# A change to a kernel

A Trainium2 kernel in raw Bass. Each change is traced through the code before it is run; then its result is given, and at the end why.

## The inputs

The reference program's inputs, by name, type and shape:

~~~text
x: float32 [16, 64, 256]
ctx_2048: float32 [16, 64, 256]
g_xattn: float32 [1]
g_ffn: float32 [1]
L0_xattn_ln_w: float32 [256]
L0_xattn_ln_b: float32 [256]
L0_xattn_wq: float32 [2048, 256]
L0_xattn_wq_scale: float32 []
L0_xattn_q_in_scale: float32 [256]
L0_xattn_wqx: float32 [2048, 256]
L0_xattn_wqx_scale: float32 []
L0_xattn_qx_in_scale: float32 [256]
L0_xattn_wk: float32 [1024, 256]
L0_xattn_wk_scale: float32 []
L0_xattn_k_in_scale: float32 [256]
L0_xattn_wv: float32 [1024, 256]
L0_xattn_wv_scale: float32 []
L0_xattn_v_in_scale: float32 [256]
L0_xattn_w_kv_x: float32 [2048, 256]
L0_xattn_qln_w: float32 [128]
L0_xattn_qln_b: float32 [128]
L0_xattn_kln_w: float32 [128]
L0_xattn_kln_b: float32 [128]
L0_xattn_qxln_w: float32 [128]
L0_xattn_qxln_b: float32 [128]
L0_xattn_kxln_w: float32 [128]
L0_xattn_kxln_b: float32 [128]
L0_xattn_wproj: float32 [256, 4096]
L0_xattn_proj_w_scale: float32 []
L0_xattn_proj_in_scale: float32 []
L0_xattn_proj_smooth: float32 [4096]
L0_ffn_router_w: float32 [16, 256]
L0_ffn_router_bias: float32 [16]
L0_ffn_Wu: float32 [16, 256, 128]
L0_ffn_Wg: float32 [16, 256, 128]
L0_ffn_Wd: float32 [16, 128, 256]
L0_ffn_Su: float32 [1, 256, 256]
L0_ffn_Sg: float32 [1, 256, 256]
L0_ffn_Sd: float32 [1, 256, 256]
~~~

## The kernel

This version passes the check below. Parts that the changes do not touch are left out, as marked.

~~~python
from contextlib import ExitStack
import numpy as np
import concourse.bass as bass
from concourse import mybir
F32 = mybir.dt.float32
F16 = mybir.dt.float16
BF16 = mybir.dt.bfloat16
U16 = mybir.dt.uint16
U32 = mybir.dt.uint32
ALU = mybir.AluOpType
ACT = mybir.ActivationFunctionType
AX = mybir.AxisListType
P = 128
NB, S, H = 16, 64, 256
TOK = NB * S
NT = TOK // P
HC = H // P
D = 128
NH, G = 16, 8
NE, TOPK, FE = 16, 2, 128
NSH = 2
NX = NE + NSH
EPS = 1e-5
FP8_MAX = 448.0
SCORE_SCALE = 1.0 / float(np.sqrt(D))
WKV_SCALE = 64.0
BR = P // 2
NSTEP = TOK // BR
NROWV = 2 * NE + NSTEP + 8
CAP = TOK
SLOTS = NE * CAP
NBLK = 48
NPAIR = NBLK // 4
ROW = H + 1
WE = 3 * H
TOPG = [(0, 6), (6, 7), (7, 8)]
POSG = [(0, 6), (6, 8)]
# ... lines 38 to 43 stand in the diff
for _name, _w in (("lnw", HC), ("lnb", HC), ("in_k", HC), ("in_q", HC), ("in_v", HC), ("in_qx", HC),
                  ("qw", 1), ("kw", 1), ("qxw", 1), ("kxw", 1), ("qb", 1), ("kb", 1), ("qxb", 1), ("kxb", 1),
                  ("smooth", 2 * NH), ("s_q", 1), ("s_k", 1), ("s_qx", 1), ("s_v", 1),
                  ("s_proj", 1), ("s_pin", 1), ("g_x", 1), ("g_f", 1)):
    COL[_name] = (_n, _n + _w)
    _n += _w
NCOL = _n
BANKS = [("k", 0), ("q", 0), ("q", 1), ("v", 0),
         ("k", 1), ("q", 2), ("q", 3), ("v", 1),
         ("kx", 0), ("qx", 0), ("qx", 1), ("vx", 0),
         ("kx", 1), ("qx", 2), ("qx", 3), ("vx", 1)]
XORDER = ("k", "q", "v", "qx")
FOLDS = [(kind, b, c) for group in (BANKS[0:4], BANKS[4:8], BANKS[8:12], BANKS[12:16])
         for kind, b in group for c in range(2)]
NFOLD = len(FOLDS) // 4
BY_POOL = [5, 7, 9, 11]
ON_PE = [0]
for _kind, _b, _c in FOLDS:
    ON_PE.append(ON_PE[-1] + (_kind != "vx"))
def ge(eng, sem, value):
# ... lines 64 to 68 left out
def shared_tile(u):
    return u if u < FIRST else u - NPAIR if u >= FIRST + NPAIR else None
# ... lines 71 to 74 left out
def scattered_back(s):
    return 32 * (s // 3 + 1)
# ... lines 77 to 86 left out
def build(nc, x, cols, rowc, ident, cen, tri, slot, ctxT, wkvN, wqN, wkN, wvN, wqxN, wpT, rwT, wffn, out):
    ctx = ExitStack()
    with ctx:
# ... lines 90 to 93 left out
        def sem(name):
            return ctx.enter_context(nc.semaphore(name))
        NU = 4
# ... lines 97 to 100 left out
        probT_ps = bank("probT_ps")
        score_ps = bank("score_ps")
        pv_both = ctx.enter_context(nc.psum_tensor("pv_ps", [P, 1024], F32))
        pv_ps = [pv_both[:, 0:512], pv_both[:, 512:1024]]
        out_ps = bank("out_ps")
        wide_ps = [score_ps, out_ps]
        xs = sb("xs", [P, NT * H], F32)
        colv = sb("colv", [P, NCOL], F32)
        rowv = sb("rowv", [P, NROWV], F32)
        idf = sb("idf", [P, P], F32)
# ... lines 111 to 129 left out
        xT = sb("xT", [P, HC, TOK], F32)
        xin = sb("xin", [P, XW], BF16)
        qT = sb("qT", [P, 2, 8, P], F32)
# ... lines 133 to 143 left out
        wraw = {"q": vv[:, :, :].rearrange("p a t -> p (a t)").bitcast(BF16),
                "qx": arena[:, 4096:8192].bitcast(BF16),
                "k": kT[:, :, :, :].rearrange("p a h t -> p (a h t)").bitcast(BF16),
                "v": qT[:, 0, :, :].rearrange("p h t -> p (h t)").bitcast(BF16)}
# ... lines 148 to 173 left out
        gate = sb("gate", [P, 3], F32)
# ... lines 175 to 181 left out
            at[0] += n
            assert at[0] <= 22528
            return room[:, at[0] - n:at[0]]
        wall = carve(NX * WE)
        zrow_late = carve((NT - HOME) * TOPK * ROW).rearrange("p (t k r) -> p t k r", k=TOPK, r=ROW)
        zrow_first = wkv_stage[:, 0:HOME * TOPK * ROW].rearrange("p (t k r) -> p t k r", k=TOPK, r=ROW)
        zrow = [zrow_first, zrow_late]
        sil = [carve(256) for _ in range(2)]
        hid = [carve(256) for _ in range(2)]
        zTb = [carve(512).rearrange("p (b c t) -> p b c t", b=2, c=HC) for _ in range(2)]
        zb = [carve(2 * ROW).rearrange("p (b r) -> p b r", b=2) for _ in range(3)]
        yb = [carve(512).rearrange("p (b d) -> p b d", b=2) for _ in range(3)]
        logits = carve(NT * NE).rearrange("p (t e) -> p t e", t=NT)
        biased = carve(NT * NE).rearrange("p (t e) -> p t e", t=NT)
        expd = carve(NT * NE).rearrange("p (t e) -> p t e", t=NT)
        onehot = carve(NT * TOPK * NE).rearrange("p (t k e) -> p t k e", t=NT, k=TOPK)
        picked = carve(NT * TOPK * NE).rearrange("p (t k e) -> p t k e", t=NT, k=TOPK)
        square = carve(NE * NE).rearrange("p (e f) -> p e f", f=NE)
        zT = xT
# ... lines 201 to 206 stand in the diff
        trih = sb("trih", [P, P], F16)
        oneh = sb("oneh", [P, P], F16)
        slots = sb("slots", [P, NT * TOPK], U32)
        fill = sb("fill", [P, ROW], F32)
        chosen = sb("chosen", [P, NT, NE], F16)
        m8 = sb("m8", [P, NT, 8], F32)
        i8 = sb("i8", [P, NT, 8], U32)
        i8f = sb("i8f", [P, NT, 8], F32)
        rmax = sb("rmax", [P, NT], F32)
        rsum = sb("rsum", [P, NT], F32)
        etop = sb("etop", [P, NT, TOPK], F32)
        rank = sb("rank", [P, NT, TOPK], F32)
        coef = sb("coef", [P, NT, TOPK], F32)
        pos = sb("pos", [P, NT, TOPK], U32)
        count = sb("count", [P, NE], F32)
        nblk = sb("nblk", [P, NE], F32)
        lastb = sb("lastb", [P, NE], F32)
        below = sb("below", [P, 2, 4, NE], F32)
        upto = sb("upto", [P, NE, NE], F16)
# ... lines 226 to 228 left out
        bslot = sb("bslot", [P, 2 * NPAIR], U32)
        zbuf = nc.dram_tensor("zbuf", [SLOTS + P, ROW], F32).ap()
        ybuf = nc.dram_tensor("ybuf", [TOPK * TOK, H], F32).ap()
        def fold_bank(j):
            if j >= NFOLD or j in (4, 5):
                return pv_ps[j % 2]
            return (headT_ps, probT_ps)[j % 2]
# ... lines 236 to 333 left out
        rexp_done = sem("rexp_done")
        mask_done = sem("mask_done")
        rank_done = sem("rank_done")
        pos_done = sem("pos_done")
        scattered = sem("scattered")
        table_done = sem("table_done")
        zb_ld = [sem(f"zb_ld{i}") for i in range(3)]
        idx_done = sem("idx_done")
        zbT_done = sem("zbT_done")
        zbT_evac = sem("zbT_evac")
        up_done = sem("up_done")
        silu_done = sem("silu_done")
        hid_done = sem("hid_done")
        down_done = sem("down_done")
        hidT_done = sem("hidT_done")
        wfix_dve = sem("wfix_dve")
        wfix_act = sem("wfix_act")
        hidT_evac = sem("hidT_evac")
        out_done = sem("out_done")
# ... lines 353 to 358 stand in the diff
        zbT_ps = [out_ps, pv_ps[1]]
        hidT_ps = [proj_ps[1], probT_ps]
        route_ps = proj_ps[1][:, 0:NT * NE].rearrange("p (t e) -> p t e", e=NE)
        count_ps = proj_ps[1][:, NT * NE:(NT + 1) * NE]
        ZBANKS = [(proj_ps[0], 0, 2), (proj_ps[1], 2, 4), (proj_ps[0], 4, 6), (proj_ps[0], 6, 7), (out_ps, 7, 8)]
        def row_of(t, k):
            return zrow[0][:, t, k, :] if t < HOME else zrow[1][:, t - HOME, k, :]
        def logits_of(t0, t1):
# ... lines 367 to 372 stand in the diff
            for half in range(2):
                sp.dma_start(xs[:, half * NHT * H:(half + 1) * NHT * H].rearrange("p (t d) -> p t d", t=NHT),
                             x[half * NHT * P:(half + 1) * NHT * P, :].rearrange("(t p) d -> p t d", p=P))\
                  .then_inc(ld_x[half], 16)
            sp.wait_ge(ld_w["k"], 16)
            sp.dma_start(ctx_st.rearrange("p (c t) -> p c t", c=HC),
                         ctxT.rearrange("(c p) t -> p c t", p=P)).then_inc(ld_ctx, 16)
            sp.wait_ge(ld_w["q"], 16)
            sp.dma_start(wkv_st, wkvN).then_inc(ld_wkv, 16)
            sp.wait_ge(ld_wp, 16)
            sp.wait_ge(fill_ready, 1)
            sp.dma_start(zbuf.rearrange("(r p) w -> p r w", p=P),
                         fill[:, :].unsqueeze(1).to_broadcast([P, SLOTS // P + 1, ROW])).then_inc(fill_done, 16)
            sp.wait_ge(proj_done, 4 * NU * NT)
            for i in range(5):
                part = slice(0, NSH * WE) if i == 0 else slice((4 * i - 2) * WE, (4 * i + 2) * WE)
                sp.dma_start(wall[:, part], wffn[:, part]).then_inc(ld_we[i], 16)
            sp.wait_ge(table_done, 1)
            base = several(mybir.EngineType.SP, bbase[0:1, 0:3], SLOTS)
            sp.wait_ge(fill_done, 16)
            sp.wait_ge(scattered, 16 * NT * TOPK)
            for s in range(NPAIR):
                if s >= 3:
                    sp.wait_ge(zbT_done, s - 2)
                    sp.wait_ge(idx_done, s - 2)
                for q in range(3):
                    half, b = place(q)
                    sp.dma_start(zb[s % 3][half, b, :], zbuf[bass.ds(base[q], BR), :]).then_inc(zb_ld[s % 3], 16)
                if s + 1 < NPAIR:
# ... lines 402 to 412 stand in the diff
        def _(gp):
            for k, w in (("k", wkN), ("q", wqN), ("v", wvN), ("qx", wqxN)):
                gp.dma_start(wraw[k].rearrange("p h i -> p (h i)"), w).then_inc(ld_w[k], 16)
            def load_output_weights():
                gp.wait_ge(ld_wkv, 16)
                gp.dma_start(wp[:, :, :], wpT.rearrange("(h p) o -> p h o", p=P)).then_inc(ld_wp, 16)
            def inputs_over_scale(T):
                gp.wait_ge(xT_evac, 4)
                ge(gp, xgrid_done, T)
                gp.tensor_tensor(xin[:, :].rearrange("p (j c t) -> p j c t", j=4, c=HC),
                                 xT[:, :, bass.ds(T * P, P)].unsqueeze(1).to_broadcast([P, 4, HC, P]),
                                 sinv[:, :].rearrange("p (j c) -> p j c", j=4).unsqueeze(3)
                                 .to_broadcast([P, 4, HC, P]), ALU.mult).then_inc(xin_done, 1)
            for i, j in enumerate(BY_POOL):
                _, _, (high, low) = fold_source(j)
                gp.wait_ge(fold_hi, j + 1)
                gp.tensor_copy(high, fold_full[i % 2]).then_inc(fold_cast, 1)
                gp.wait_ge(fold_cast, i + 1)
                gp.tensor_tensor(low, fold_full[i % 2], high, ALU.subtract).then_inc(fold_pool, 1)
# ... lines 432 to 449 left out
            def variance(n, x):
# ... lines 451 to 454 left out
                gp.tensor_tensor(vw[:, :], va[:, :], newt[:, 0, :], ALU.mult).then_inc(achain, 1)
            def coefficients(n):
                gp.wait_ge(achain, n + 1)
                gp.wait_ge(root_done, n + 1)
                chained(nchain, gp.tensor_tensor(nw[:, 0, :], vw[:, :], r0[:, :], ALU.mult), 3 * n + 1)
                chained(nchain, gp.tensor_tensor(nw[:, 1, :], nw[:, 0, :], r0[:, :], ALU.mult), 3 * n + 2)
# ... lines 461 to 464 left out
                gp.tensor_tensor(cw[:, :], nw[:, 0, :], r0[:, :], ALU.mult).then_inc(coef_done, 1)
            def norm_bank(n, c, i):
                r = raw[c % 2][i].rearrange("p (h d) -> p h d", d=D)
                gp.wait_ge(coef_done, n + 1)
                gp.tensor_tensor(r, r, cw[:, 4 * i:4 * i + 4].unsqueeze(2).to_broadcast([P, 4, D]), ALU.mult)\
                  .then_inc((norm0_done, norm1_done, norm2_done)[i], 1)
            def normalise(w, s):
                gp.wait_ge(rinv_done, w + 1)
                ge(gp, probT_done, w - 1)
                gp.tensor_tensor(probn[s].rearrange("p (g t) -> p g t", t=S),
                                 prob[s].rearrange("p (g t) -> p g t", t=S),
                                 rinv[:, s, :].unsqueeze(2).to_broadcast([P, 8, S]),
                                 ALU.mult).then_inc(probn_done, 1)
# ... lines 478 to 500 left out
            def scatter(g):
# ... lines 502 to 505 left out
                for t in range(*POSG[g]):
                    for k in range(TOPK):
# ... lines 508 to 524 left out
            for s in range(NPAIR):
                gp.wait_ge(out_done, FIRST + s + 1)
                gp.wait_ge(idx_done, s + 1)
                for b in range(2):
                    gp.indirect_dma_start(ybuf, bass.IndirectOffsetOnAxis(bslot[:, 2 * s + b:2 * s + b + 1], 0),
                                          yb[s % 3][:, b, :], None, bounds_check=TOPK * TOK - 1,
                                          oob_is_err=False).then_inc(y_out[s % 3], 16)
        @block.scalar
        def _(act):
            act.dma_start(colv[:, :], cols).then_inc(ld_cols, 16)
            act.dma_start(idf[:, :], ident).then_inc(ld_small, 16)
# ... lines 536 to 538 left out
            act.dma_start(slots[:, :], slot).then_inc(ld_route, 16)
# ... lines 540 to 544 left out
            def root(n, src, mid, dst):
# ... lines 546 to 548 left out
                act.activation(dst, mid, ACT.Exp, scale=-0.5).then_inc(ln_root, 1)
            act.wait_ge(ld_small, 32)
            act.activation(cenb[:, :], cenf[:, :], ACT.Copy)
            act.activation(idb0[:, :], idf[:, :], ACT.Copy).then_inc(cen_done, 1)
            act.wait_ge(prep_done, 1)
            root(0, tw[:, 0, :], tw[:, 1, :], tw[:, 2, :])
            def fold_high(j):
# ... lines 556 to 559 left out
                src, scale, (dst, _) = fold_source(j)
                if j in BY_POOL:
                    i = BY_POOL.index(j)
                    ge(act, fold_pool, i - 1)
                    dst = fold_full[i % 2]
                act.activation(dst, src, ACT.Copy, scale=scale).then_inc(fold_hi, 1)
# ... lines 566 to 568 left out
            for c in range(HC):
                act.activation(xT[:, c, 0:P], proj_ps[1][:, c * P:(c + 1) * P], ACT.Identity,
                               scale=col("lnw", c), bias=col("lnb", c)).then_inc(xT0_evac, 1)
            def inputs_out(half):
                o = P if half == 0 else 0
                for c in range(HC):
                    act.wait_ge(xT_done, HC * half + c + 1)
                    act.activation(xT[:, c, half * 512 + o:half * 512 + 512], wide_ps[c][:, o:512], ACT.Identity,
                                   scale=col("lnw", c), bias=col("lnb", c)).then_inc(xT_evac, 1)
# ... lines 578 to 580 left out
            def evacuate(n, c, i):
                act.wait_ge(proj_done, 4 * n + i + 1)
                ge(act, headT_done, 3 * (n - 2) + i + 1)
                act.activation(raw[c % 2][i], proj_ps[i % 2][:, :], ACT.Copy).then_inc(proj_evac, 1)
            def values_out(t, c):
# ... lines 586 to 588 left out
                scale = col("s_v") if c < 2 else 1.0 / WKV_SCALE
                act.activation(vv[:, c, :], proj_ps[1][:, :], ACT.Copy, scale=scale).then_inc(v_full, 1)
            def roots(n):
# ... lines 592 to 594 left out
                act.activation(r0[:, :], vl[:, :], ACT.Exp, scale=-0.5).then_inc(root_done, 1)
            def norm_bank0(n, c):
                act.wait_ge(coef_done, n + 1)
                for h in range(4):
                    r = raw[c % 2][0][:, h * D:(h + 1) * D]
                    ins = act.activation(r, r, ACT.Copy, scale=cw[:, h:h + 1])
                ins.then_inc(norm0_done, 1)
            def heads_out(n, c, i):
# ... lines 603 to 607 left out
                if kind in ("q", "qx"):
                    dst = qT[:, c % 2, 4 * (b % 2):4 * (b % 2) + 4, :]
                else:
                    dst = kT[:, c % 2, :, :]
                ps = (headT_ps, score_ps, headT_ps)[i]
                act.activation(dst, ps[:, :].rearrange("p (h t) -> p h t", h=4), ACT.Identity,
                               scale=col(kind + "w"), bias=col(kind + "b")).then_inc(headT_evac, 1)
            def expo(w, s):
                act.wait_ge(sub_done, w + 1)
                act.activation(prob[s], prob[s], ACT.Exp, scale=SCORE_SCALE).then_inc(exp_done, 1)
            def prob_copy(w, s):
                act.wait_ge(probT_done, w + 1)
                ge(act, pv_done, w - 1)
                act.activation(probT[s], probT_ps[:, :], ACT.Copy).then_inc(prob_out, 1)
# ... lines 622 to 666 left out
            def z_out(i):
                ps, t0, t1 = ZBANKS[i]
                act.wait_ge(z_done, i + 1)
                act.activation(zT[:, :, t0 * P:t1 * P].rearrange("p c (t o) -> p c t o", o=P),
                               ps[:, 0:(t1 - t0) * HC * P].rearrange("p (t c o) -> p c t o", c=HC, o=P),
                               ACT.Copy).then_inc(z_evac, 1)
# ... lines 673 to 678 left out
            def rows_out(t):
                act.wait_ge(scale_done, 1 if t < ROWG[0][1] else 2)
                act.activation(row_of(t, 0)[:, 0:H], xs[:, t * H:(t + 1) * H], ACT.Identity, scale=tw[:, 2, t:t + 1],
                               bias=tn[:, 1, t:t + 1]).then_inc(rows_done, 1)
            def late_twins():
                act.wait_ge(rows_done, NT)
                act.activation(zrow[1][:, :, 1, 0:H], zrow[1][:, :, 0, 0:H], ACT.Copy).then_inc(twin_done, 1)
# ... lines 686 to 691 left out
            def block_rows(s):
                act.wait_ge(zbT_done, s + 1)
                ge(act, up_done, FIRST + s - 1)
                act.activation(zTb[s % 2].rearrange("p b c t -> p (b c t)"), zbT_ps[s % 2][:, :],
                               ACT.Copy).then_inc(zbT_evac, 1)
            def block_weights(s):
# ... lines 698 to 700 left out
                act.activation(wfix[s % 3][:, 1, :], wall[:, bass.ds(base, WE)], ACT.Copy).then_inc(wfix_act, 1)
# ... lines 702 to 709 left out
            def hidden_out(s):
                act.wait_ge(hidT_done, s + 1)
                ge(act, down_done, FIRST + s - 1)
                act.activation(hidT[s % 2], hidT_ps[s % 2][:, 0:2 * P].rearrange("p (b t) -> p b t", b=2),
                               ACT.Copy).then_inc(hidT_evac, 1)
# ... lines 715 to 747 left out
            bases = [fourth_base(s) for s in range(4)]
            act.wait_ge(fill_done, 16)
            act.wait_ge(scattered, 16 * NT * TOPK)
            for s in range(3):
                fourth_rows(s, bases[s])
            for i in range(1, 5):
                act.wait_ge(ld_we[i], 16)
            for s in range(2):
                block_rows(s)
                block_weights(s)
            fourth_rows(3, bases[3])
            for s in range(NPAIR):
                unit_silu(FIRST + s)
                if s + 2 < NPAIR:
                    block_rows(s + 2)
                hidden_out(s)
                if s + 2 < NPAIR:
                    block_weights(s + 2)
                if s + 4 < NPAIR:
# ... lines 767 to 772 stand in the diff
                kind, b, c = FOLDS[j]
                if kind == "vx":
                    return
                before = None if j < 2 or j in (4, 5) else j - 4 if 6 <= j < 10 else j - 2
                if before in BY_POOL:
                    pe.wait_ge(fold_hi, before + 1)
                elif before is not None:
                    ge(pe, fold_lo, low_on("dve", before))
                pe.wait_ge(ld_wkv if kind == "kx" else ld_w[kind], 16)
                m = cenf if kind == "kx" else idb0 if kind == "v" else cenb
                for h in range(4):
                    mm = pe.matmul(fold_bank(j)[:, h * D:(h + 1) * D],
                                   wraw[kind][:, 4 * b + h, c * P:c * P + P], m[:, :], start=True, stop=True)
                mm.then_inc(fold_done, 1)
            pe.wait_ge(ld_small, 32)
            pe.wait_ge(cen_done, 1)
            for j in range(2):
                fold(j)
            pe.wait_ge(xn_done, 1)
            for c in range(HC):
                mm = pe.transpose(proj_ps[1][:, c * P:(c + 1) * P], xn[:, c * P:c * P + P], idf[:, :])
            mm.then_inc(xT0_done, 1)
            def input_transposes(half):
# ... lines 796 to 798 left out
                for c in range(HC):
                    for j in range(1 - half, NHT):
                        t = NHT * half + j
                        mm = pe.transpose(wide_ps[c][:, j * P:(j + 1) * P],
                                          xn[:, t * H + c * P:t * H + c * P + P], idf[:, :])
                    mm.then_inc(xT_done, 1)
            input_transposes(0)
            def project(t, c, i):
# ... lines 807 to 812 left out
                ps = proj_ps[i % 2][:, :]
                first = isinstance(t, int) and t == 0
                if first:
                    j = FOLDS.index((kind, b, 1))
# ... lines 817 to 819 left out
                if kind in ("kx", "vx"):
# ... lines 821 to 823 left out
                    for a, w in ((ctxh, wkvh), (ctxh, wkvl), (ctxl, wkvh)):
                        for ch in range(HC):
                            lhs = a[:, ch, bass.ds(t * P, P)]
                            mm = pe.matmul(ps, lhs, w[:, ch, o:o + 512], start=(k == 0), stop=(k == 5))
                            k += 1
                else:
                    j = XORDER.index(kind)
                    pe.wait_ge(xgrid_done, t + 1)
                    for ch in range(HC):
                        lhs = xq[:, bass.ds(t * XW + (j * HC + ch) * P, P)]
                        for w in (whi, wlo):
                            mm = pe.matmul(ps, lhs, w[kind][:, ch, 512 * b:512 * b + 512],
                                           start=(k == 0), stop=(k == 3))
                            k += 1
                mm.then_inc(proj_done, 1)
            def head_transposes(n, c, i):
# ... lines 840 to 844 left out
                ps = (headT_ps, score_ps, headT_ps)[i]
                for h in range(4):
                    if i > 0:
                        dst = ps[:, :].rearrange("p (g b h s) -> p g b h s", g=2, b=2, h=2)\
                            [:, h // 2, :, h % 2, :]
                    else:
                        dst = ps[:, h * P:(h + 1) * P]
                    mm = pe.transpose(dst, raw[c % 2][i][:, h * D:(h + 1) * D], idf[:, :])
                mm.then_inc(headT_done, 1)
            def scores(w, s):
                pe.wait_ge(headT_evac, 3 * w + 3)
                ge(pe, sub_done, w)
                for g in range(4):
                    for b in range(2):
                        for h in range(2):
                            half = slice(h * S, (h + 1) * S)
                            mm = pe.matmul(score_ps[half, (2 * g + b) * S:(2 * g + b + 1) * S],
                                           qT[:, s, 2 * g + b, half], kT[:, s, g, b * S:(b + 1) * S],
                                           start=True, stop=True)
                mm.then_inc(score_done, 1)
            def prob_transposes(w, s):
                pe.wait_ge(probn_done, w + 1)
                ge(pe, prob_out, w)
                for g in range(4):
                    mm = pe.transpose(probT_ps[:, g * P:(g + 1) * P], probn[s][:, g * P:(g + 1) * P], idf[:, :])
                mm.then_inc(probT_done, 1)
            def values(w, u):
# ... lines 872 to 877 left out
                for g in range(4):
                    for b in range(2):
                        rows = slice(b * S, (b + 1) * S)
                        mm = pe.matmul(pv_ps[b][:, g * P:(g + 1) * P], vv[rows, u, g * D:(g + 1) * D],
                                       pT[rows, g * P:(g + 1) * P], start=True, stop=True)
                mm.then_inc(pv_done, 1)
            def output(w, u, tile):
# ... lines 885 to 887 left out
                for h in range(8):
                    mm = pe.matmul(out_ps[:, 0:H], catq[u % 2][:, h * P:(h + 1) * P], wp[:, 8 * u + h, :],
                                   start=(u == 0 and h == 0), stop=(u == NU - 1 and h == 7))
                mm.then_inc(op_done, 1)
            def z_transposes(i):
                ps, t0, t1 = ZBANKS[i]
# ... lines 894 to 901 left out
                for t in range(t0, t1):
                    for c in range(HC):
                        o = ((t - t0) * HC + c) * P
                        mm = pe.transpose(ps[:, o:o + P], row_of(t, 0)[:, c * P:c * P + P], idf[:, :])
                mm.then_inc(z_done, 1)
            def router(t0, t1):
# ... lines 908 to 912 left out
                for t in range(t0, t1):
                    for c in range(HC):
                        mm = pe.matmul(logits_of(t, t + 1)[:, 0, :], zT[:, c, t * P:(t + 1) * P],
                                       rws[:, c, :], start=(c == 0), stop=(c == HC - 1))
                if t0 > 0:
                    mm.then_inc(logit_done, 1)
            def ranks(g):
# ... lines 920 to 923 left out
                for t in range(t1 - 1):
                    j = max(t + 1, t0)
                    mm = pe.matmul(route_ps[:, j:t1, :], oneh[:, :],
                                   chosen[:, t:t + 1, :].to_broadcast([P, t1 - j, NE]), start=False, stop=False,
                                   skip_group_check=True)
                if t1 == NT:
                    for t in range(NT):
                        mm = pe.matmul(count_ps, oneh[:, :], chosen[:, t, :], start=False, stop=(t == NT - 1),
                                       skip_group_check=True)
                mm.then_inc(rank_done, 1)
# ... lines 934 to 976 left out
            def unit_up(u, z, w):
                ge(pe, hid_done, u - 1)
                for b in range(2):
                    for m in range(2):
                        o = (2 * b + m) * P
                        for c in range(HC):
                            mm = pe.matmul(up_ps[u % 2][:, o:o + P], w(b, c, m), z(b, c),
                                           start=(c == 0), stop=(c == HC - 1))
                mm.then_inc(up_done, 1)
            def unit_down(u, base):
                pe.wait_ge(hid_done, u + 1)
                ge(pe, out_done, u - 1)
                if u == 1:
                    pe.wait_ge(y_done, NU * NT)
                for b in range(2):
                    h = hid[u % 2][:, b * P:(b + 1) * P]
                    mm = pe.matmul(down_ps[u % 2][:, 0:H], h, wall[:, base[b] + 2 * H:base[b] + 3 * H],
                                   start=(b == 0), stop=(b == 1))
                mm.then_inc(down_done, 1)
# ... lines 996 to 1007 left out
            def block_transposes(s):
# ... lines 1009 to 1012 left out
                for b in range(2):
                    for c in range(HC):
                        mm = pe.transpose(zbT_ps[s % 2][:, (2 * b + c) * P:(2 * b + c + 1) * P],
                                          zb[s % 3][:, b, c * P:(c + 1) * P], idf[:, :])
                mm.then_inc(zbT_done, 1)
            def offsets(s):
                return [NSH * WE + v for v in several(mybir.EngineType.PE, bwall[s:s + 1, 0:2], (NE - 1) * WE)]
            def block_up(s, base):
# ... lines 1021 to 1025 left out
                for b in range(2):
                    o = slice(b * 2 * P, (b + 1) * 2 * P)
                    for c in range(HC):
                        pe.matmul(up_ps[u % 2][0:BR, o], zTb[s % 2][:, b, c, 0:BR],
                                  wall[:, bass.ds(base[b] + 2 * c * P, 2 * P)], start=(c == 0), stop=(c == HC - 1))
                        mm = pe.matmul(up_ps[u % 2][BR:P, o], zTb[s % 2][:, b, c, BR:P],
                                       wfix[s % 3][:, b, 2 * c * P:2 * (c + 1) * P], start=(c == 0), stop=(c == HC - 1))
                mm.then_inc(up_done, 1)
            def hidden_transposes(s):
# ... lines 1035 to 1037 left out
                for b in range(2):
                    mm = pe.transpose(hidT_ps[s % 2][:, b * P:(b + 1) * P], hid[u % 2][:, b * P:(b + 1) * P], idf[:, :])
                mm.then_inc(hidT_done, 1)
            def block_down(s, base):
                u = FIRST + s
                pe.wait_ge(hidT_evac, s + 1)
                ge(pe, out_done, u - 1)
                for b in range(2):
# ... lines 1046 to 1048 left out
                    mm = pe.matmul(down_ps[u % 2][BR:P, o], hidT[s % 2][:, b, BR:P],
                                   wfix[s % 3][:, b, 2 * H:WE], start=True, stop=True)
                mm.then_inc(down_done, 1)
# ... lines 1052 to 1093 left out
            block_transposes(0)
            unit_down(FIRST - 1, shared)
            block_transposes(1)
            block_up(0, base)
            block_transposes(2)
            hidden_transposes(0)
            for s in range(NPAIR):
                if s + 1 < NPAIR:
                    block_up(s + 1, following)
                block_down(s, base)
                base = following
                if s + 2 < NPAIR:
                    following = offsets(s + 2)
                if s + 3 < NPAIR:
                    block_transposes(s + 3)
                if s + 1 < NPAIR:
                    hidden_transposes(s + 1)
            end = FIRST + NPAIR
            for u in range(end, NUNIT):
# ... lines 1113 to 1118 stand in the diff
            def link(ins):
                links[0] += 1
                ins.then_inc(dchain, 1)
                ve.wait_ge(dchain, links[0])
            def newton(r, v, a, b):
                link(ve.tensor_tensor(a, v, r, ALU.mult))
                link(ve.tensor_tensor(b, a, r, ALU.mult))
                link(ve.tensor_scalar(a, b, -0.5, 1.5, ALU.mult, ALU.add))
                link(ve.tensor_tensor(r, r, a, ALU.mult))
            def row_stats(t0, t1, loads=None):
                for t in range(t0, t1):
                    if loads and t % NHT == 0:
                        ve.wait_ge(loads[t // NHT], 16)
                    ins = ve.bn_stats(tst[:, t, :], xs[:, t * H:(t + 1) * H])
                link(ins)
                for t in range(t0, t1):
                    ins = ve.bn_aggr(tmv[:, t, :], tst[:, t, :])
                link(ins)
            ve.wait_ge(ld_cols, 16)
# ... lines 1138 to 1141 left out
            for x, h0, h1, scale in ((0, 0, 4, "s_k"), (0, 4, NLH, "s_q"), (1, 4, NLH, "s_qx")):
                ve.tensor_copy(lnW[:, x, h0:h1], col(scale).to_broadcast([P, h1 - h0]))
            link(ve.memset(lnW[:, 1, 0:4], 1.0 / WKV_SCALE))
            ve.memset(newt[:, 0, :], -0.5)
            ve.memset(newt[:, 1, :], 1.5)
            link(ve.reciprocal(lnI[:, :, :], lnW[:, :, :]))
            link(ve.tensor_tensor(lnI[:, :, :], lnI[:, :, :], lnI[:, :, :], ALU.mult))
            ve.tensor_scalar(epsc[:, :, :], lnI[:, :, :], D * EPS, None, ALU.mult)
            a0, b0 = COL["qw"][0], COL["kxw"][1]
            ve.tensor_scalar(colv[:, a0:b0], colv[:, a0:b0], float(np.sqrt(D)), None, ALU.mult).then_inc(prep_done, 1)
# ... lines 1152 to 1154 left out
            ve.tensor_scalar(gate[:, 0:1], th[:, 0:1], col("s_proj"), None, ALU.mult)
            link(ve.tensor_copy(gate[:, 1:2], th[:, 1:2]))
            link(ve.tensor_scalar(gate[:, 2:3], gate[:, 0:1], col("s_pin"), None, ALU.mult))
            row_stats(0, NT, ld_x)
            var, mean = tmv[:, :, 1], tmv[:, :, 0]
            ve.tensor_scalar(tw[:, 0, :], var, 1.0 + EPS, EPS * EPS, ALU.mult, ALU.add).then_inc(ln_in, 1)
            ve.wait_ge(ln_root, 1)
            newton(tw[:, 2, :], tw[:, 0, :], tw[:, 4, :], tw[:, 5, :])
            link(ve.scalar_tensor_tensor(tn[:, 1, :], mean, -1.0, tw[:, 2, :], ALU.mult, ALU.mult))
            def rows_normal(t0, t1):
                for t in range(t0, t1):
                    ins = ve.tensor_scalar(xn[:, t * H:(t + 1) * H], xs[:, t * H:(t + 1) * H],
                                           tw[:, 2, t:t + 1], tn[:, 1, t:t + 1], ALU.mult, ALU.add)
# ... lines 1168 to 1170 left out
            def fold_low(j):
# ... lines 1172 to 1174 left out
                src, scale, (high, low) = fold_source(j)
                ve.scalar_tensor_tensor(low, src, scale, high, ALU.mult, ALU.subtract).then_inc(fold_lo, 1)
# ... lines 1177 to 1185 left out
            def inputs_mag(T):
                ve.wait_ge(xabs_done, T + 1)
                ve.tensor_scalar(xm[:, :], xm[:, :].bitcast(BF16), 128.0, 3.0, ALU.mult, ALU.max).then_inc(xmag_done, 1)
            in3 = xin[:, :].rearrange("p (j c t) -> p j c t", j=4, c=HC)
            ve.wait_ge(xT0_evac, HC)
            ve.tensor_tensor(in3, xT[:, :, 0:P].unsqueeze(1).to_broadcast([P, 4, HC, P]),
                             sinv[:, :].rearrange("p (j c) -> p j c", j=4).unsqueeze(3)
                             .to_broadcast([P, 4, HC, P]), ALU.mult).then_inc(xin_done, 1)
# ... lines 1194 to 1216 left out
            def over_smooth(w, u, y=yv):
                ve.wait_ge(pv_done, w + 1)
                ve.tensor_tensor(y[:, :].rearrange("p (h b s) -> p b h s", b=2, s=S),
                                 pv_both[:, :].rearrange("p (b h s) -> p b h s", b=2, s=S),
                                 smi[:, 8 * u:8 * u + 8].unsqueeze(1).unsqueeze(3).to_broadcast([P, 2, 8, S]),
                                 ALU.mult).then_inc(y_done, 1)
# ... lines 1223 to 1229 left out
            def values_mag(w):
# ... lines 1231 to 1233 left out
                ve.tensor_scalar(ym[:, :], ya[:, :], 128.0, 3.0, ALU.mult, ALU.max).then_inc(mag_done, 1)
# ... lines 1235 to 1254 left out
            def softmax_sub(w, s):
                ve.wait_ge(max_done, w + 1)
                ge(ve, probn_done, w - 1)
                ve.tensor_tensor(prob[s].rearrange("p (g t) -> p g t", t=S),
                                 score_ps[:, :].rearrange("p (g t) -> p g t", t=S),
                                 mx[:, :].unsqueeze(2).to_broadcast([P, 8, S]),
                                 ALU.subtract).then_inc(sub_done, 1)
            def residual(t):
                ve.wait_ge(op_done, NU * (t + 1))
                xt = xs[:, bass.ds(t * H, H)]
                ve.scalar_tensor_tensor(xt, out_ps[:, 0:H], gate[:, 2:3], xt, ALU.mult, ALU.add)\
# ... lines 1266 to 1268 left out
            def step(t, c):
# ... lines 1270 to 1299 left out
                spread = c == 1 and live(n, -NU)
                if live(n, 3):
                    values_clip(n - 3)
                if spread:
# ... lines 1304 to 1306 left out
                if spread:
# ... lines 1308 to 1310 left out
                if spread:
# ... lines 1312 to 1317 left out
            def route_constants():
                ve.wait_ge(ld_route, 64)
                ve.tensor_copy(trih[:, :], trif[:, :])
                ve.tensor_scalar(fill[:, H:ROW].bitcast(U32), slots[:, 0:1], float(TOPK * TOK), None,
                                 ALU.add).then_inc(fill_ready, 1)
                link(ve.tensor_tensor(upto[:, :, :], iota.unsqueeze(1).to_broadcast([P, NE, NE]),
                                      iota.unsqueeze(2).to_broadcast([P, NE, NE]), ALU.is_le))
            def rows_in(g):
# ... lines 1326 to 1329 left out
                link(ins)
                ve.tensor_scalar(tw[:, 0, t0:t1], var[:, t0:t1], EPS, None, ALU.add).then_inc(ln_in, 1)
            def rows_scale(g):
# ... lines 1333 to 1335 left out
                ve.scalar_tensor_tensor(tn[:, 1, r], mean[:, r], -1.0, tw[:, 2, r], ALU.mult, ALU.mult)\
                  .then_inc(scale_done, 1)
            def index_words(g):
                t0, t1 = ((0, HOME), (HOME, NT))[g]
                ve.tensor_copy(zrow[g][:, :, :, H:ROW].bitcast(U32),
                               slots[:, TOPK * t0:TOPK * t1].rearrange("p (t k a) -> p t k a", k=TOPK, a=1))\
                  .then_inc(index_done, 1)
            def late_rows():
                ve.wait_ge(scale_done, 3)
                for t in range(HOME, NT):
                    ve.tensor_scalar(row_of(t, 0)[:, 0:H], xs[:, t * H:(t + 1) * H],
                                     tw[:, 2, t:t + 1], tn[:, 1, t:t + 1], ALU.mult, ALU.add).then_inc(rows_done, 1)
            def route_best(g):
# ... lines 1349 to 1351 left out
                link(ve.tensor_copy(logits[:, r, :], logits_of(t0, t1)))
                link(ve.tensor_tensor(biased[:, r, :], logits[:, r, :],
                                      rowv[:, 0:NE].unsqueeze(1).to_broadcast([P, t1 - t0, NE]), ALU.add))
                for t in range(t0, t1):
                    ins = ve.max(m8[:, t, :], biased[:, t, :])
                link(ins)
            def route_choice(g):
                t0, t1 = TOPG[g]
                r, wide = slice(t0, t1), [P, t1 - t0, TOPK, NE]
                for t in range(t0, t1):
                    ins = ve.max_index(i8[:, t, :], m8[:, t, :], biased[:, t, :])
                link(ins)
                link(ve.tensor_copy(i8f[:, r, :], i8[:, r, :]))
                link(ve.tensor_tensor(onehot[:, r, :, :], iota.unsqueeze(1).unsqueeze(1).to_broadcast(wide),
                                      i8f[:, r, 0:TOPK].unsqueeze(3).to_broadcast(wide), ALU.is_equal))
                ve.tensor_tensor(chosen[:, r, :], onehot[:, r, 0, :], onehot[:, r, 1, :], ALU.add).then_inc(mask_done, 1)
            def route_shift():
                link(ve.tensor_reduce(rmax[:, :], logits[:, :, :], AX.X, ALU.max))
                ve.tensor_tensor(expd[:, :, :], logits[:, :, :], rmax[:, :].unsqueeze(2).to_broadcast([P, NT, NE]),
                                 ALU.subtract).then_inc(rexp_in, 1)
            def route_weights():
                wide = [P, NT, TOPK, NE]
                ve.wait_ge(rexp_done, 1)
                link(ve.tensor_tensor(picked[:, :, :, :], onehot[:, :, :, :],
                                      expd[:, :, :].unsqueeze(2).to_broadcast(wide), ALU.mult))
# ... lines 1377 to 1385 stand in the diff
                ve.wait_ge(rank_done, g + 1)
                link(ve.tensor_tensor(picked[:, r, :, :], onehot[:, r, :, :],
                                      route_ps[:, r, :].unsqueeze(2).to_broadcast(wide), ALU.mult))
                link(ve.tensor_reduce(rank[:, r, :], picked[:, r, :, :], AX.X, ALU.add))
                if t1 == NT:
                    link(ve.tensor_copy(count[:, :], count_ps))
                ve.scalar_tensor_tensor(pos[:, r, :], i8f[:, r, 0:TOPK], float(CAP),
                                        rank[:, r, :], ALU.mult, ALU.add).then_inc(pos_done, 1)
            def block_table():
                few = square.rearrange("p e f -> p (e f)").rearrange("p (e b) -> p e b", b=NSTEP)
                link(ve.tensor_tensor(few, count[:, :].unsqueeze(2).to_broadcast([P, NE, NSTEP]),
                                      full.unsqueeze(1).to_broadcast([P, NE, NSTEP]), ALU.is_gt))
                link(ve.tensor_reduce(nblk[:, :], few, AX.X, ALU.add))
                link(ve.tensor_tensor(square, upto[:, :, :], nblk[:, :].unsqueeze(1).to_broadcast([P, NE, NE]), ALU.mult))
                link(ve.tensor_reduce(lastb[:, :], square, AX.X, ALU.add))
                wide = [P, 4, NE]
                link(ve.tensor_tensor(below[:, 0, :, :], lastb[:, :].unsqueeze(1).to_broadcast(wide),
                                      block_no.unsqueeze(2).to_broadcast(wide), ALU.is_le))
                link(ve.tensor_tensor(below[:, 1, :, :], below[:, 0, :, :],
                                      nblk[:, :].unsqueeze(1).to_broadcast(wide), ALU.mult))
                link(ve.tensor_reduce(bnum[:, 0:2, :], below[:, :, :, :], AX.X, ALU.add))
                link(ve.scalar_tensor_tensor(bnum[:, 2, :], bnum[:, 1, :], -float(BR), block_row, ALU.mult, ALU.add))
                link(ve.scalar_tensor_tensor(bnum[:, 3, :], bnum[:, 0, :], float(CAP), bnum[:, 2, :], ALU.mult, ALU.add))
                ve.tensor_scalar(bwall, bnum[:, 0, :], float(NE - 1), float(WE), ALU.min, ALU.mult)
                ve.tensor_scalar(bbase, bnum[:, 3, :], float(SLOTS), None, ALU.min).then_inc(table_done, 1)
            def unit_hidden(u):
# ... lines 1412 to 1418 left out
                ve.tensor_tensor(h, m[:, :, 1, :], q, ALU.mult).then_inc(hid_done, 1)
# ... lines 1420 to 1424 left out
            def row_places(s):
                ve.wait_ge(zb_ld[s % 3], landed(s))
                ve.tensor_copy(bslot[:, 2 * s:2 * s + 2].unsqueeze(2), zb[s % 3][:, :, H:ROW].bitcast(U32))\
                  .then_inc(idx_done, 1)
            def unit_out(u):
                ve.wait_ge(down_done, u + 1)
                t = shared_tile(u)
                if t is not None:
                    xt = xs[:, t * H:(t + 1) * H]
                    ve.scalar_tensor_tensor(xt, down_ps[u % 2][:, 0:H], gate[:, 1:2], xt, ALU.mult, ALU.add)\
                      .then_inc(out_done, 1)
                    return
                s = u - FIRST
                if s >= 3:
                    ve.wait_ge(y_out[s % 3], 32 * (s // 3))
                ve.tensor_copy(yb[s % 3].rearrange("p b d -> p (b d)"), down_ps[u % 2][:, :]).then_inc(out_done, 1)
# ... lines 1441 to 1489 left out
            unit_out(FIRST - 2)
            route_weights()
            unit_out(FIRST - 1)
            end = FIRST + NPAIR
            ve.wait_ge(table_done, 1)
            for i in range(1, 5):
                ve.wait_ge(ld_we[i], 16)
            for s in range(2):
                block_weights(s)
                row_places(s)
            for s in range(NPAIR):
                unit_hidden(FIRST + s)
                if s > 0:
                    unit_out(FIRST + s - 1)
                if s + 2 < NPAIR:
                    block_weights(s + 2)
                    row_places(s + 2)
            unit_out(end - 1)
            for u in range(end, NUNIT):
# ... lines 1509 to 1515 stand in the diff
                    ins = ve.scalar_tensor_tensor(xt, yg[:, t, k, :], coef[:, t, k:k + 1], xt, ALU.mult, ALU.add)
                    if k == 0:
                        link(ins)
                ins.then_inc(y_ready, 1)
def kernel(**inputs):
    import concourse.bacc as bacc
    from concourse.bass_utils import run_bass_kernel_spmd as run
    v = {k: np.asarray(a) for k, a in inputs.items()}
    at = {k[len("L0_xattn_"):]: a for k, a in v.items() if k.startswith("L0_xattn_")}
    ff = {k[len("L0_ffn_"):]: a for k, a in v.items() if k.startswith("L0_ffn_")}
    def per_row(a):
        return np.ascontiguousarray(a.reshape(-1, P).T)
    def by_head(w):
        return w.reshape(-1, D, H).transpose(1, 0, 2).reshape(D, -1)
    def by_chunk(w):
        return w.reshape(HC, P, -1).transpose(1, 0, 2).reshape(P, -1)
    def everywhere(a):
        return np.broadcast_to(a.reshape(1, 1), (P, 1))
    cols = np.concatenate(
        [per_row(at[k]) for k in ("ln_w", "ln_b", "k_in_scale", "q_in_scale", "v_in_scale", "qx_in_scale",
                                  "qln_w", "kln_w", "qxln_w", "kxln_w", "qln_b", "kln_b", "qxln_b", "kxln_b",
                                  "proj_smooth")]
        + [everywhere(a) for a in (at["wq_scale"], at["wk_scale"], at["wqx_scale"], at["wv_scale"],
                                   at["proj_w_scale"], at["proj_in_scale"], v["g_xattn"], v["g_ffn"])], axis=1)
    rowc = np.concatenate([ff["router_bias"], np.arange(NE), BR * np.arange(NSTEP)]).astype(np.float32)
    number = 4 * np.arange(P)[:, None] + np.arange(4)[None, :]
# ... lines 1542 to 1548 stand in the diff
    wud = np.stack([experts(ff["Wu"], ff["Su"]), experts(ff["Wg"], ff["Sg"])], axis=3).reshape(NX, P, 2 * H)
    wffn = np.concatenate([wud, np.concatenate([ff["Sd"][0].reshape(NSH, FE, H), ff["Wd"]], axis=0)], axis=2)
    wffn = wffn.transpose(1, 0, 2).reshape(P, NX * WE)
    arrays = {
        "x": v["x"].reshape(TOK, H), "cols": cols, "rowc": rowc, "ident": np.eye(P, dtype=np.float32),
        "cen": np.eye(P, dtype=np.float32) - np.float32(1.0 / D),
        "tri": np.triu(np.ones((P, P), np.float32), 1), "slot": slot.astype(np.uint32),
        "ctxT": v["ctx_2048"].reshape(TOK, H).T,
        "wkvN": np.concatenate([by_head(at["w_kv_x"][:G * D]), by_chunk(at["w_kv_x"][G * D:].T)], axis=1),
        "wqN": by_head(at["wq"]), "wkN": by_head(at["wk"]), "wvN": by_head(at["wv"]),
        "wqxN": by_head(at["wqx"]), "wpT": at["wproj"].T, "rwT": ff["router_w"].T, "wffn": wffn,
    }
    nc = bacc.Bacc("TRN2", target_bir_lowering=False, num_devices=1)
    feed, args = {}, []
    for name, a in arrays.items():
        a = np.ascontiguousarray(a)
        feed["in_" + name] = a
        args.append(nc.dram_tensor("in_" + name, a.shape, mybir.dt.from_np(a.dtype), kind="ExternalInput").ap())
    args.append(nc.dram_tensor("out_y", (TOK, H), F32, kind="ExternalOutput").ap())
    build(nc, *args)
    r = run(nc, [feed], core_ids=[0])
    return r.results[0]["out_y"].reshape(NB, S, H)
~~~

## The check

Each version is built for the chip and then run in the instruction-level simulator with its race detector on. The run must end, and the outputs must be finite and agree with the reference within bounds. A version can fail by a data race, a semaphore race, a deadlock, NaN or inf, wrong values, a read of memory that it has not written, or a refusal by the build. The simulator fills memory that was never written with NaN and refuses most reads of bytes that still belong to an earlier tile.

## Change 1, to the kernel above

~~~diff
--- before.py
+++ after.py
@@ -38,6 +38,8 @@
 HOME = 7
 ROWG = [(0, 6), (6, 7), (7, 8)]
 FIRST = 6
+MIXED = (1, 3, 5)
+ADDED = tuple(t for t in range(NT) if t not in MIXED)
 NUNIT = NT + NPAIR
 COL = {}
 _n = 0
@@ -201,6 +203,8 @@
         hidT = [qT[:, i, 0:2, :] for i in range(2)]
         wfix = [a[:, 0:2 * WE].rearrange("p (b o) -> p b o", b=2)
                 for a in (reg1, reg2, vv[:, :, :].rearrange("p a t -> p (a t)"))]
+        spread = [qT[:, k, 2 + i, :] for i in range(len(MIXED)) for k in range(TOPK)]
+        mix_of = [out_ps[:, 0:H], out_ps[:, H:2 * H], pv_ps[1][:, 0:H]]
         yg = wp[:, :, :].rearrange("p h o -> p (h o)").bitcast(F32).rearrange("p (t k d) -> p t k d", t=NT, k=TOPK)
         rws = sb("rws", [P, HC, NE], F32)
         trif = sb("trif", [P, P], F32)
@@ -353,6 +357,10 @@
         y_out = [sem(f"y_out{i}") for i in range(3)]
         yg_ld = [sem(f"yg_ld{t}") for t in range(NT)]
         y_ready = sem("y_ready")
+        weights_done = sem("weights_done")
+        spread_done = sem("spread_done")
+        mix_done = sem("mix_done")
+        mix_out = sem("mix_out")
         stored = sem("stored")
         up_ps = [proj_ps[0], headT_ps]
         down_ps = [score_ps, pv_ps[0]]
@@ -367,6 +375,7 @@
             return route_ps[:, t0:t1, :] if t1 < NT else out_ps[:, H:H + NE].unsqueeze(1)
         def several(engine, row, most):
             return nc.values_load_multi_w_load_instructions(row, engines=[engine], min_val=0, max_val=most)[1]
+        yrows = ybuf.rearrange("(t p k) d -> t p k d", k=TOPK, t=NT)
         block = ctx.enter_context(nc.Block())
         @block.sync
         def _(sp):
@@ -402,11 +411,13 @@
                     base = several(mybir.EngineType.SP, bbase[s + 1:s + 2, 0:3], SLOTS)
             for i in range(3):
                 sp.wait_ge(y_out[i], scattered_back(max(range(i, NPAIR, 3))))
-            yrows = ybuf.rearrange("(k t p) d -> t p k d", k=TOPK, t=NT)
-            for t in range(NT):
+            for t in range(0, NT, 2):
                 sp.dma_start(yg[:, t, :, :], yrows[t]).then_inc(yg_ld[t], 16)
             for t in range(NT):
-                sp.wait_ge(y_ready, t + 1)
+                if t in MIXED:
+                    sp.wait_ge(mix_out, MIXED.index(t) + 1)
+                else:
+                    sp.wait_ge(y_ready, ADDED.index(t) + 1)
                 sp.dma_start(out[t * P:(t + 1) * P, :], xs[:, t * H:(t + 1) * H]).then_inc(stored, 16)
             sp.wait_ge(stored, 16 * NT)
         @block.gpsimd
@@ -767,6 +778,18 @@
                     fourth_rows(s + 4, fourth_base(s + 4))
             for u in range(FIRST + NPAIR, NUNIT):
                 unit_silu(u)
+            act.wait_ge(weights_done, 1)
+            for i, t in enumerate(MIXED):
+                for k in range(TOPK):
+                    act.activation(spread[TOPK * i + k], idf[:, :], ACT.Copy, scale=coef[:, t, k:k + 1])\
+                       .then_inc(spread_done, 1)
+            for i in range(3):
+                act.wait_ge(y_out[i], scattered_back(max(range(i, NPAIR, 3))))
+            for t in range(1, NT, 2):
+                act.dma_start(yg[:, t, :, :], yrows[t]).then_inc(yg_ld[t], 16)
+            for i, t in enumerate(MIXED):
+                act.wait_ge(mix_done, i + 1)
+                act.activation(xs[:, t * H:(t + 1) * H], mix_of[i], ACT.Copy).then_inc(mix_out, 1)
         @block.tensor
         def _(pe):
             def fold(j):
@@ -1113,6 +1136,14 @@
                 shared_up(u)
             for u in range(end, NUNIT):
                 unit_down(u, shared)
+            pe.wait_ge(out_done, NUNIT)
+            for i, t in enumerate(MIXED):
+                pe.matmul(mix_of[i], idf[:, :], xs[:, t * H:(t + 1) * H], start=True, stop=False)
+                pe.wait_ge(spread_done, TOPK * (i + 1))
+                pe.wait_ge(yg_ld[t], 16)
+                for k in range(TOPK):
+                    mm = pe.matmul(mix_of[i], spread[TOPK * i + k], yg[:, t, k, :], start=False, stop=(k == TOPK - 1))
+                mm.then_inc(mix_done, 1)
         @block.vector
         def _(ve):
             links = [0]
@@ -1377,9 +1408,10 @@
                 link(ve.tensor_reduce(etop[:, :, :], picked[:, :, :, :], AX.X, ALU.add))
                 link(ve.tensor_reduce(rsum[:, :], etop[:, :, :], AX.X, ALU.add))
                 link(ve.reciprocal(rsum[:, :], rsum[:, :]))
-                link(ve.scalar_tensor_tensor(coef[:, :, :], etop[:, :, :], gate[:, 1:2],
-                                             rsum[:, :].unsqueeze(2).to_broadcast([P, NT, TOPK]),
-                                             ALU.mult, ALU.mult))
+                ve.scalar_tensor_tensor(coef[:, :, :], etop[:, :, :], gate[:, 1:2],
+                                        rsum[:, :].unsqueeze(2).to_broadcast([P, NT, TOPK]),
+                                        ALU.mult, ALU.mult).then_inc(weights_done, 1)
+                ve.wait_ge(weights_done, 1)
             def route_pos(g):
                 t0, t1 = POSG[g]
                 r, wide = slice(t0, t1), [P, t1 - t0, TOPK, NE]
@@ -1509,7 +1541,7 @@
                 unit_hidden(u)
             for u in range(end, NUNIT):
                 unit_out(u)
-            for t in range(NT):
+            for t in ADDED:
                 xt = xs[:, t * H:(t + 1) * H]
                 ve.wait_ge(yg_ld[t], 16)
                 for k in range(TOPK):
@@ -1542,7 +1574,7 @@
     rowc = np.concatenate([np.broadcast_to(rowc[None, :], (P, NROWV - 8)), number, BR * number],
                           axis=1).astype(np.float32)
     tk = np.arange(NT * TOPK)
-    slot = (tk % TOPK * TOK + tk // TOPK * P)[None, :] + np.arange(P)[:, None]
+    slot = (tk // TOPK * P * TOPK + tk % TOPK)[None, :] + TOPK * np.arange(P)[:, None]
     def experts(we, ws):
         a = np.concatenate([ws[0].reshape(H, NSH, FE).transpose(1, 0, 2), we], axis=0)
         return a.reshape(NX, HC, P, FE).transpose(0, 2, 1, 3)
~~~

### Trace

**Step 1. The hunks in order.**
- Constants: `MIXED = (1, 3, 5)`, `ADDED = (0, 2, 4, 6, 7)`.
- Buffers: `spread` is six [128, 128] views of `qT`; `mix_of` is `out_ps[:, 0:H]`, `out_ps[:, H:2 * H]`, `pv_ps[1][:, 0:H]`.
- Semaphores: `weights_done`, `spread_done`, `mix_done`, `mix_out`.
- `yrows` moves to build scope, with the row order `(t p k)`.
- SP: loads only even tiles; waits on `mix_out` or `y_ready` before each store.
- ACT: after its last `unit_silu`, writes `spread`, loads odd tiles, copies `mix_of[i]` into `xs`.
- PE: after the last `unit_down`, three accumulation groups of three matmuls.
- DVE: `coef` now increments `weights_done`; the last loop covers `ADDED`.
- Host: `slot` gets a new formula.

**Step 2. Do the new slot numbers match the new view?** Column tk = 2t + k gives `slot` = 256t + k + 2p. The view `(t p k)` puts (t, p, k) at 256t + 2p + k. For t = 0, p = 0, k = 1 both give 1; for t = 3, p = 5, k = 0 both give 778; for t = 7, p = 127, k = 1 both give 2047. The filler rows carry `slots[:, 0:1]` + 2048, now 2p + 2048, from 2048 to 2302. All exceed `bounds_check=TOPK * TOK - 1`, so they are still dropped. The numbering is consistent.

**Step 3. Are all tiles loaded and all waits reachable?** SP loads t = 0, 2, 4, 6 and ACT loads 1, 3, 5, 7, each after the three `y_out` totals. DVE needs 0, 2, 4, 6 and 7; PE needs 1, 3 and 5. ACT issues its loads before its first `mix_done` wait, and `spread_done` reaches 6 before that. PE first waits `out_done` at `NUNIT`; each `unit_out` gives one increment, through either branch, and DVE finishes those before the `ADDED` loop. SP waits y_ready 1, mix_out 1, y_ready 2, mix_out 2, y_ready 3, mix_out 3, y_ready 4, y_ready 5. Five and three increments exist, so no cycle is formed.

**Step 4. Are the semaphores sound?** `weights_done` has one increment, from DVE, and DVE waits for it before going on, as `link` did. `spread_done`, `mix_done` and `mix_out` each have a single incrementing engine. Each `yg_ld[t]` belongs to one DMA of 16. No wait can be met by a foreign increment.

**Step 5. Who owns the `spread` bytes?** `hidT[i]` is `qT[:, i, 0:2, :]`, while `spread` takes heads 2, 3 and 4 of both halves, so the two are disjoint. The printed earlier users of those heads are the `wraw["v"]` view, `heads_out` and `scores`; all belong to phases before the block units. The room behind `carve` and the definitions of `reg1` and `reg2` are left out, so an overlap there cannot be read. The local `spread` in `step` is a separate name inside that function. `coef` is complete at `weights_done`, and `idf` is loaded early and has no later printed write.

**Step 6. Is the arithmetic right and are operands legal?** The first matmul gives `idf`.T @ xs = xs. The next two use diag(coef), which is its own transpose, and give coef times the `yg` row. The sum equals the DVE form. Stationary operands are 128 by 128 fp32, moving ones 128 by 256, and outputs 1 KiB per partition, within one bank. `start=True` stands only on the first of three, and `coef` already includes the gate. The values should be right if the accesses are ordered.

**Step 7. Is `xs` ordered?** PE reads `xs` of tile t after every `unit_out`. ACT overwrites it after `mix_done` i + 1, carried by the last matmul of the group, and matmuls complete in program order. SP stores after `mix_out`. DVE's last loop touches other tiles. This closes.

**Step 8. Are the mix banks free at entry?** `out_ps` and `pv_ps[1]` were last `zbT_ps`, read by ACT in `block_rows`. Those reads precede the block units whose `unit_out` is counted in `out_done`. `down_ps` is `score_ps` and `pv_ps[0]`, other banks. Entry is safe.

**Step 9. Are the three groups ordered against ACT's copies?** `out_ps` is a bank tensor, and 2 × 256 fp32 columns are 2 KiB, exactly one bank. So `mix_of[0]` and `mix_of[1]` share a bank in all four quadrants.

PE, i = 0: `pe.matmul(mix_of[0], ..., start=True, stop=False)`, two more, then `mix_done` = 1. PE, i = 1: the very next instruction is `pe.matmul(mix_of[1], idf[:, :], xs[...], start=True, stop=False)`, with no wait in front of it. `spread_done` 4 and `yg_ld[3]` are waited for only after it.

ACT, i = 0: `act.wait_ge(mix_done, 1)`, then an activation that reads `out_ps[:, 0:256]` and increments `mix_out`. PE never waits on `mix_out`; SP alone does. The PE write of columns 256 to 511 and the ACT read of columns 0 to 255 are therefore unordered, and both become ready at the same `mix_done` event.

Could disjoint columns excuse it? The Trainium skill's page "PSUM — Partial Sum Buffer" says that a TensorE write and a ScalarE read in the same bank and quadrant collide even at disjoint columns. The hardware raises an error instead of arbitrating, and a colliding read can return wrong data. The clearing of written bits by the second `start=True` does no harm by itself, since only bits are cleared and the first group has ended. The collision remains.

**Step 10. The last group.** For i = 2 PE writes `pv_ps[1]`, another bank from the one ACT is reading, so that group adds no conflict. The second and third matmuls of group 1 can also meet the copy of group 0.

**Step 11. Weighing.** Addressing, counts, arithmetic and buffer ownership close on the printed lines. What stays open is the pair of accesses to the bank of `out_ps`: ACT's copy of `mix_of[0]` against PE's first matmul into `mix_of[1]`, with no semaphore between them on any schedule. The forecast is a data race in the form of a PSUM bank conflict. The remaining chance of passing rests on a detector that compares only byte ranges.

Verdict before the run: it fails with a data race (chance of passing: 27 in 100).

### Result

The version failed with a data race.

~~~text
PsumBankConflict: PSUM bank conflict (core 0): Activation READ(out_ps) and the earlier PE WRITE(out_ps) both use PSUM bank 7, partitions 0-31, and nothing orders them: the earlier instruction is PE instruction #2594 and engine Activation is only synchronized with PE instructions through #2593.
Prior Instruction I-4963 :  PE Matmult out=[dt.float32@out_ps_set+256:[[512, 128], [1, 256]]] in=[dt.float32@xs_set+768:[[2048, 128], [1, 256]], dt.float32@idf_set:[[128, 128], [1, 128]]] start_tensor_calc=True stop_tensor_calc=False tile_size=(128, 128) tile_position=(0, 0) 
Current Instruction I-2375 : ACT Activation wait:S[mix_done]>=1 out=[dt.float32@xs_set+256:[[2048, 128], [1, 256]]] in=[dt.float32@out_ps_set:[[512, 128], [1, 256]], 0, 1, 0] func=ActivationFunctionType.Copy  update:S[mix_out]++1
~~~

## Trying a fix

Step 9 found it: PE's write at `out_ps_set+256` is the first matmul into `mix_of[1]`, and Activation's read at `out_ps_set`, waiting for `mix_done` 1, copies `mix_of[0]`. Both use bank 7. `mix_of[1]` needs another free bank; `score_ps` is one after `out_done` reaches `NUNIT`.

~~~diff
--- before.py
+++ after.py
@@ -205,5 +205,5 @@
                 for a in (reg1, reg2, vv[:, :, :].rearrange("p a t -> p (a t)"))]
         spread = [qT[:, k, 2 + i, :] for i in range(len(MIXED)) for k in range(TOPK)]
-        mix_of = [out_ps[:, 0:H], out_ps[:, H:2 * H], pv_ps[1][:, 0:H]]
+        mix_of = [out_ps[:, 0:H], score_ps[:, 0:H], pv_ps[1][:, 0:H]]
         yg = wp[:, :, :].rearrange("p h o -> p (h o)").bitcast(F32).rearrange("p (t k d) -> p t k d", t=NT, k=TOPK)
         rws = sb("rws", [P, HC, NE], F32)
~~~

The three groups now use `out_ps`, `score_ps` and `pv_ps[1]`, three separate banks, so no copy meets a later group's write. The last printed use of `score_ps` is as `down_ps[0]`, read by DVE in `unit_out`, and PE waits for all `NUNIT` increments of `out_done` first. No wait or count changes. The remaining risk is a second fault behind the first, such as an overlap of `spread` on left-out lines. A pass is likely. Chance of passing: 88 in 100.

The patched version passed the check.

The run confirms that a separate bank for `mix_of[1]` removes the conflict and that no second fault shows in the simulator; the patched version was not run on a chip. That `score_ps` is free by then was read from the printed lines alone; its uses on left-out lines were not read, and only the clean run speaks for them. The patch cures the fault. It adds no wait and gives up neither an overlap nor a part of the change. Another place to mend was PE's loop, with a wait for `mix_out` 1 before group 1, at the price of that overlap.

## Why change 1 failed

The rule is that two engines' accesses to one PSUM bank and quadrant need an order even at disjoint columns. It comes from the message and from the Trainium skill's PSUM page.

By that page a chip could be harmed too: where the two accesses overlap in time, it raises `PSUM_COLLISION`, returns status 1004, and the colliding read mostly gets wrong data. Not run on a chip.

Before the change DVE did these sums in SBUF, without PSUM.

The trace in hindsight. The forecast was right. Step 9 decided it, and the message names exactly the pair that it found. One phrase in it is inexact: only ACT's copy waits for `mix_done`. PE's first matmul of group 1 waits for no semaphore after group 0 and follows it in queue order, which leaves the pair unordered all the same.

Step 10 holds: the later matmuls of group 1 could also meet the copy, and group 2 writes another bank.

Step 5 rested on left-out lines for `reg1`, `reg2` and the room behind `carve`. The patched version keeps the `spread` line, so the simulator found no fault there. It also keeps the new slot order, the semaphore counts and the diagonal matmuls, which settles steps 2, 3, 4 and 6 for the simulator.

To carry over. When two engines use the same PSUM bank and quadrant, as when PE fills one column half while another engine copies out the other, check that a semaphore orders the two accesses, or place them in different banks or quadrants; disjoint columns do not separate them.
